# A change to a kernel

A Trainium2 kernel in raw Bass. Each change is traced through the code before it is run; then its result is given, and at the end why.

## The inputs

From the reference program:

~~~python
kernel_name = 'mk_adaln_attn_ffn_d2_seqx_r8_e5ee10'
~~~

The reference program's inputs, by name, type and shape:

~~~text
x: float32 [4, 256, 256]
fside_BxSxS_0: float32 [4, 256, 256]
cond_512: float32 [4, 64]
L0_cond_w: float32 [256]
L0_cond_u: float32 [256]
L0_attn_Wq: float32 [3072, 256]
L0_attn_Wk: float32 [3072, 256]
L0_attn_Wv: float32 [2048, 256]
L0_attn_Wo: float32 [256, 2048]
L0_cond2_w: float32 [256]
L0_cond2_u: float32 [256]
L0_ffn_w1: float32 [1024, 256]
L0_ffn_b1: float32 [1024]
L0_ffn_gamma: float32 [1024]
L0_ffn_beta: float32 [1024]
L0_ffn_w2: float32 [256, 1024]
L0_ffn_b2: float32 [256]
L1_cond_w: float32 [256]
L1_cond_u: float32 [256]
L1_attn_q_a_w: float32 [192, 256]
L1_attn_q_a_ln_w: float32 [192]
L1_attn_q_b_w: float32 [3072, 192]
L1_attn_kv_a_w: float32 [128, 256]
L1_attn_kv_a_ln_w: float32 [64]
L1_attn_kv_b_w: float32 [4096, 64]
L1_attn_o_w: float32 [256, 2048]
L1_attn_idx_wq_b_w: float32 [2048, 192]
L1_attn_idx_wk_w: float32 [128, 256]
L1_attn_idx_kn_w: float32 [128]
L1_attn_idx_kn_b: float32 [128]
L1_attn_idx_wproj_w: float32 [16, 256]
L1_cond2_w: float32 [256]
L1_cond2_u: float32 [256]
L1_ffn_W_up: float32 [1024, 256]
L1_ffn_W_gate: float32 [1024, 256]
L1_ffn_W_down: float32 [256, 1024]
~~~

## The kernel

This version passes the check below. Parts that the changes do not touch are left out, as marked.

~~~python
from contextlib import ExitStack
import numpy as np
import concourse.bass as bass
from concourse import mybir
F32 = mybir.dt.float32
F32R = mybir.dt.float32r
BF16 = mybir.dt.bfloat16
ACT = mybir.ActivationFunctionType
ALU = mybir.AluOpType
AX = mybir.AxisListType
P = 128
B, T, C = 4, 256, 256
N = B * T
# ... lines 14 to 17 left out
DN, DR = 128, 64
# ... lines 19 to 22 left out
HALF = N // 2
MAGIC = 12582912.0
SWAP = [p ^ 16 for p in range(32)]
class Chain:
    def __init__(self, eng, sem):
        self.eng, self.sem, self.n, self.reg, self.k = eng, sem, 0, None, 0
# ... lines 29 to 37 left out
    def loop(self, reg, start, k):
        self.at, self.reg, self.k, self.start = self.n, reg, k, start
        self.n -= start * k
    def close(self, rounds):
        took = self.n + self.start * self.k - self.at
        assert took == self.k, f"the body takes {took} steps"
        self.n, self.reg = self.at + rounds * self.k, None
def pick(t, at, cols):
    if isinstance(at, int):
        return t[:, at, cols]
    return t[:, bass.ds(at, 1), cols].rearrange("p a n -> p (a n)")
def adaln_block(nc, a, out, stop=None, dbgo=None):
    ctx = ExitStack()
    def sem(name):
        return ctx.enter_context(nc.semaphore(name))
    total = nc.sbuf_usable_end
    base0 = (nc.sbuf_base + 63) // 64 * 64
    class Arena:
        def __init__(self, at):
            self.at = at
# ... lines 58 to 64 stand in the diff
        keep = Arena(base0)
        gtok = keep("gtok", [P, 3 * KC, NT, P])
        xtok = keep("xtok", [P, NT, C])
        yhi = keep("yhi", [P, KC, N], F32R)
# ... lines 69 to 78 stand in the diff
        ew = keep("ew", [P, 4 * KC])
        w1q = keep("w1q", [P, KC, F], BF16)
        w2q = keep("w2q", [P, NF, C], BF16)
        wsum = keep("wsum", [P, 8])
        wmean = keep("wmean", [P, 8])
        wrec = keep("wrec", [P, 8])
        half = keep("half", [P, 4])
        clipc = keep("clipc", [P, 2])
        m = Arena(keep.at)
        tabc = m("tabc", [P, HALF])
        tabs = m("tabs", [P, HALF])
        kt = m("kt", [P, KC, N])
        ek = m("ek", [P, KC, N])
        ekv = m("ekv", [P, KC, N])
        gbuf = [m(n, [P, HALF]) for n in ("nf", "nb", "df", "db", "euk", "dd")]
        nb, db = gbuf[1], gbuf[3]
        gg = m("gg", [P, HALF])
        wst, whi, wlo = ([m(f"{n}{x}", [P, KC, 384], F32 if n == "wst" else F32R) for x in range(2)]
                         for n in ("wst", "whi", "wlo"))
        wvst = m("wvst", [P, KC, 256])
        wvhi = m("wvhi", [P, KC, 256], F32R)
# ... lines 100 to 111 stand in the diff
        rsh = [m(f"rsh{x}", [P, HALF]) for x in range(2)]
        negm = [m(f"negm{x}", [P, 2]) for x in range(2)]
        sums = [m(f"sums{x}", [P, 2]) for x in range(2)]
        rsum = [m(f"rsum{x}", [P, 2]) for x in range(2)]
        pre = Arena(at)
        xt = pre("xt", [P, KC, N])
        y32 = pre("y32", [P, KC, N])
        gbuf2 = [pre(n + "2", [P, HALF]) for n in ("nf", "nb", "df", "db", "euk", "dd")]
        assert pre.at <= at_end
        def gate_buffers(gu, prologue=False):
            return gbuf2 if prologue and gu % 2 else gbuf
        R0 = keep.at
        e = Arena(R0 + 4096)
        wtern = [e(f"wtern{x}", [P, 2048]) for x in range(2)]
# ... lines 126 to 131 stand in the diff
        ikt = k2("ikt", [P, N])
        vl = k2("vl", [P, NT, KVR])
        iw = k2("iw", [P, NT, H])
        wabs = k2("wabs", [P, 2, H * KVR])
        wvo = k2("wvo", [P, PAIRS, C])
        at2 = k2.at
        hw = Arena(at2)("hw", [P, H, 576])
        q2 = Arena(at2)
        qrhi = q2("qrhi", [P, 2, N], F32R)
        qrlo = q2("qrlo", [P, 2, N], F32R)
        e = Arena(hw_end := at2 + H * 576 * 4)
# ... lines 143 to 151 left out
        e = Arena(hw_end)
        wfst = Arena(R0)("wfst", [P, KC, 464])
        f_ = Arena(R0 + 4096)
        wfhi = f_("wfhi", [P, KC, 464], F32R)
        wflo = f_("wflo", [P, KC, 464], F32R)
        ropec, ropes = (f_(n, [P, 2, DR]) for n in ("ropec", "ropes"))
# ... lines 158 to 168 left out
        rp = f_("rp", [P, 4, DR])
        fs = [f_(f"fs{x}", [P, 32]) for x in range(2)]
        assert f_.at <= R0 + 32 * 1024, f_.at - R0
        i1 = Arena(R0 + 32 * 1024)
        tabc1, tabs1 = (i1(n, [P, HALF]) for n in ("tabc1", "tabs1"))
# ... lines 174 to 176 left out
        assert i1.at <= R0 + 42 * 1024, i1.at - R0
        i1 = Arena(R0)
        tabc2, tabs2 = (i1(n, [P, HALF]) for n in ("tabc2", "tabs2"))
        it1 = [i1(f"it{x}", [P, HALF]) for x in range(2)]
        ish = [i1(f"ish{x}", [P, HALF]) for x in range(2)]
        acc = i1("acc", [P, NT, T])
        ust = i1("ust", [P, 2048])
        assert i1.at <= R0 + 32 * 1024, i1.at - R0
        i2 = Arena(q2.at)
        iq = [i2(f"iq{x}", [P, N]) for x in range(2)]
        rl = [i2(f"rl{x}", [P, 384]) for x in range(4)]
        top8 = i2("top8", [P, NT, 8])
        biasb = i2("biasb", [P, NT, T], BF16)
        causb = i2("causb", [P, 2, T], BF16)
        p1 = [i2(f"p1{x}", [P, 384]) for x in range(2)]
        pt1 = [i2(f"pt1{x}", [P, 384]) for x in range(2)]
        ot1 = i2("ot1", [P, N])
        negm1 = [i2(f"negm1{x}", [P, 2]) for x in range(2)]
        sums1 = [i2(f"sums1{x}", [P, 2]) for x in range(2)]
# ... lines 196 to 201 stand in the diff
        silu = [j1(f"silu{x}", [P, HALF]) for x in range(2)]
        h32 = [j1(f"h32{x}", [P, HALF]) for x in range(2)]
        xo = [j1(f"xo{x}", [P, 2 * C]) for x in range(2)]
# ... lines 205 to 211 stand in the diff
        out_bank = ps[7]
        up_bank, gate_bank, down_bank = ps[0:2], ps[2:4], ps[4:6]
        qturn = [ps[x][:, 0:C // 2].bitcast(BF16) for x in range(2)]
        turn2 = ps[2][:, :].bitcast(BF16)
        ffn1 = [[ps[3], ps[4]], [ps[5], ps[6]]]
        ffn2 = [ps[7], ps[7]]
        fturn, fproj, fout = ps[0:2], ps[2:4], ps[4:6]
# ... lines 219 to 225 left out
        s_euk, s_scan, s_dd, s_sums, s_gg, s_gused = (sem(n) for n in (
# ... lines 227 to 230 left out
        s_chunk, s_free = sem("chunk_ready"), [sem(f"chunk_bank{x}_free") for x in range(2)]
        s_qk, s_rope, s_v = sem("qk_ready"), sem("rope_ready"), sem("v_ready")
        s_shuf, s_t2 = sem("rope_swapped"), sem("rope_sin_ready")
# ... lines 234 to 239 stand in the diff
        s_pause = sem("pause")
        phase = sem("phase_done")
        in_e, in_hw, in_f, in_i, in_i2 = (sem("in_" + n) for n in ("e", "hw", "f", "i", "i2"))
        in_t0 = [sem(f"in_tern{k}") for k in range(2)]
        s_abs, s_tot, s_wscale, s_round, s_tern = (sem(n) for n in (
# ... lines 245 to 262 left out
        j_abs, j_tot, j_scale, j_round, j_tern = (sem("j_" + n) for n in ("abs", "total", "scale", "rounded", "ternary"))
# ... lines 264 to 267 left out
        def barrier(eng, k):
            eng.drain().then_inc(phase, 1)
# ... lines 270 to 308 left out
        NGATED = 6
# ... lines 310 to 332 left out
        def _(sp):
            sp.dma_start(par[:, :, :], a["par"]).then_inc(in_par, 16)
            sp.dma_start(condb[:, :, :], a["cond"]).then_inc(in_par, 16)
# ... lines 336 to 354 left out
            sp.wait_ge(s_gused, 2 * NGATED + 1)
            sp.wait_ge(s_rev, 2 * NGATED + 1)
# ... lines 357 to 421 left out
                    sp.dma_start(out[:, bass.ds(n * 4 + 2 * x, 2), :], xo[x][:, :].rearrange("p (t c) -> p t c", t=2)).then_inc(j_out[x], 16)
            for x in range(2):
                sp.wait_ge(j_out[x], 16 + 16 * NT // 4)
# ... lines 425 to 431 stand in the diff
            ch.wait()
            for t in (ident, identb):
                gp.affine_select(out=t[:, :], in_=t[:, :], compare_op=ALU.not_equal, fill=1.0, base=0,
                                 pattern=[[-1, P]], channel_multiplier=1).then_inc(s_const, 1)
            def gate_sums(gu, kcols, prologue=False):
                nf, nb, df, db, euk, dd = gate_buffers(gu, prologue)
                gp.wait_ge(s_scan, gu + 1)
                ch.did(gp.tensor_tensor(nf[:, :], nf[:, :], nb[:, :], ALU.add))
                ch.did(gp.tensor_tensor(df[:, :], df[:, :], db[:, :], ALU.add))
# ... lines 441 to 443 left out
                ch.did(gp.tensor_tensor(nf[:, :], nf[:, :], nb[:, :], ALU.add))
                gp.tensor_tensor(df[:, :], df[:, :], dd[:, :], ALU.add).then_inc(s_sums, 1)
            def split_w(x, hd):
                gp.wait_ge(s_whi, hd + 1)
                gp.tensor_tensor(wlo[x][:, :, :], wst[x][:, :, :], whi[x][:, :, :].bitcast(F32), ALU.subtract).then_inc(s_wlo, 1)
            def split_wv(i):
                gp.wait_ge(s_wvhi, i + 1)
                gp.tensor_tensor(wvlo[:, :, :], wvst[:, :, :], wvhi[:, :, :].bitcast(F32), ALU.subtract).then_inc(s_wvlo, 1)
            def rope_sin(rn):
                for w in range(2):
                    gp.wait_ge(s_shuf, rn + w + 1)
                    gp.tensor_tensor(rsh[w][:, :], rsh[w][:, :], tabs[:, :], ALU.mult).then_inc(s_t2, 1)
            gp.wait_ge(in_k, 16)
            for gu in range(2 * KC):
                bh, c = divmod(gu, KC)
                gate_sums(gu, kt[:, c, bh * HALF:(bh + 1) * HALF], True)
                if gu == 0:
                    split_w(0, 0)
                    split_wv(0)
            gp.wait_ge(in_tab, 32)
            rope_sin(0)
            split_w(1, 1)
            def body(i, g, last):
                rope_sin(i * 4 + 2)
                if g:
                    gate_sums(i * 2 + 4, pick(kt, i % 2, slice(0, HALF)))
                if not last:
                    split_w(0, i * 2 + 2)
                    split_wv(i + 1)
                    rope_sin(i * 4 + 4)
                if g:
# ... lines 475 to 480 stand in the diff
                return
            ch.step(gp.memset(wabs[QR - P:P, 1, :], 0.0))
            gp.wait_ge(in_e, 64)
            def steps(t, x, on):
                if on(1):
                    gp.wait_ge(e_ve, t)
                    gp.tensor_tensor(sm[1 - x][:, 9:10], sm[1 - x][:, 8:9], half[:, 0:1], ALU.pow).then_inc(e_rstd, 1)
                if on(2):
                    gp.tensor_tensor(xb[x][:, :], pick(xtok, t - 2, slice(0, C)), b2b[:, :], ALU.add).then_inc(e_xb, 1)
                if on(1):
                    gp.wait_ge(e_z, t)
                    ch.step(gp.tensor_tensor(hb[1 - x][:, :], hb[1 - x][:, :], gamb[:, :], ALU.mult))
                    gp.tensor_tensor(hb[1 - x][:, :], hb[1 - x][:, :], betb[:, :], ALU.add).then_inc(e_beta, 1)
# ... lines 494 to 497 left out
            gp.tensor_tensor(wflo[:, :, :], wfst[:, :, :], wfhi[:, :, :].bitcast(F32), ALU.subtract).then_inc(f_wlo, 1)
            barrier(gp, 2)
            def fsteps(t, x, on):
                if on(1):
                    gp.wait_ge(f_bn, t)
                    gp.tensor_tensor(fs[1 - x][:, 12:15], fs[1 - x][:, 8:11], half[:, 0:3], ALU.pow).then_inc(f_rstd, 1)
            skewed(gp, fsteps)
            def split_q(n, x):
                gp.wait_ge(q_whi, n + 1)
                gp.tensor_tensor(wilo[x][:, :, :], wi[x][:, :, :], wihi[x][:, :, :].bitcast(F32), ALU.subtract).then_inc(q_wlo, 1)
            split_q(0, 0)
            split_q(1, 1)
            barrier(gp, 3)
            if stop == 25:
# ... lines 512 to 517 stand in the diff
                                 pattern=[[0, B], [-1, T]], channel_multiplier=1).then_inc(i_init, 1)
                gp.affine_select(out=causb[:, qt, :], in_=causb[:, qt, :], compare_op=ALU.is_ge, fill=-1e9, base=qt * P,
                                 pattern=[[-1, T]], channel_multiplier=1).then_inc(i_init, 1)
            def rope_q(n, x, w, tab, first=False):
# ... lines 522 to 525 left out
                gp.tensor_tensor(iq[x][:, w * HALF:(w + 1) * HALF], ish[w][:, :], it1[w][:, :], ALU.add).then_inc(q_ready, 1)
# ... lines 527 to 550 left out
            for k in range(3):
                gp.wait_ge(j_clip, 2 * k + 2)
                gp.tensor_scalar(wt[k][:, :], uround[:, :], -1.0, 1.0, ALU.mult, ALU.add).then_inc(j_tern, 1)
# ... lines 554 to 561 left out
            with gp.Fori(0, 2) as n:
                for f in range(NF):
                    gp.wait_ge(j_hhi, n * NF + (f + 1))
                    gp.tensor_tensor(hlo[:, f, :], h32[f % 2][:, :], hhi[:, f, :].bitcast(F32), ALU.subtract).then_inc(j_hlo, 1)
        @block.scalar
        def _(act):
# ... lines 568 to 580 left out
            def split_w(x, hd):
                act.wait_ge(in_w[x], (hd - x) * 8 + 16)
                act.wait_ge(s_wused, hd + 1)
                act.activation(whi[x][:, :, :], wst[x][:, :, :], ACT.Copy).then_inc(s_whi, 1)
            def split_wv(i):
                act.wait_ge(in_wv, i * 16 + 16)
                act.wait_ge(s_wvused, i + 1)
                act.activation(wvhi[:, :, :], wvst[:, :, :], ACT.Copy).then_inc(s_wvhi, 1)
            def copy_chunk(g, bank, dst, done, scale=1.0, src=None):
                act.wait_ge(s_chunk, g + 1)
                src = chunk_bank[bank][:, :] if src is None else src
                act.activation(dst, src, ACT.Copy, scale=scale).then_inc(done, 1)
                act.drain().then_inc(s_free[bank], 1)
            QS = DN ** -0.5
            def qkv_chunk(g, bank, x, kind, w):
                if kind == "q":
                    copy_chunk(g, bank, qn[x][:, w * HALF:(w + 1) * HALF], s_qk, QS)
                elif kind == "k":
# ... lines 599 to 604 stand in the diff
                    last = act.activation(pr[par_][:, q, :], score_bank[par_][:, q * T:(q + 1) * T], ACT.Exp,
                                          bias=negm[par_][:, q:q + 1], accum_out=sums[par_][:, q:q + 1])
                last.then_inc(s_exp, 1)
            def upper_y(gu):
                bh, c = divmod(gu, KC)
                cols = slice(bh * HALF, (bh + 1) * HALF)
                act.wait_ge(s_y, gu + 1)
                act.activation(yhi[:, c, cols], y32[:, c, cols], ACT.Copy).then_inc(s_yhi, 1)
# ... lines 613 to 629 left out
                first_chunk(n)
            upper_y(2)
            first_chunk(3)
# ... lines 633 to 641 stand in the diff
                for src, r in ((ekv, nb), (ek, db)):
                    act.activation(r[:, :], pick(src, ci, slice(bh * HALF, (bh + 1) * HALF)), ACT.Copy)
                act.drain().then_inc(s_rev, 1)
            gate_copy(4, 0, 0)
            def ternary_abs(k):
# ... lines 647 to 649 left out
                act.activation(wround[:, :], wtern[k][:, :], ACT.Abs, accum_out=wsum[:, k:k + 1]).then_inc(s_abs, 1)
            def ternary_round(k):
# ... lines 652 to 655 left out
                act.activation(wround[:, :], wtern[k][:, :], ACT.Copy, bias=MAGIC, scale=wrec[:, k:k + 1]).then_inc(s_round, 1)
            def body(i, g, last):
                for h, (front, tail) in enumerate(chunks(g, last)):
                    for s in range(4):
# ... lines 660 to 671 left out
                        for kind, w in front[s]:
                            gi, bank = chunk_at(i, h, kind, w), bank_at(i, h, kind, w)
                            if kind in "qk":
                                qkv_chunk(gi, bank, 1 - h, kind, w)
# ... lines 676 to 681 stand in the diff
                            gate_copy(i * 2 + (5 + h), i % 2 if h == 0 else (i + 1) % 2, 1 - h)
                        for kind, w in tail[s]:
                            if kind == "v":
# ... lines 685 to 689 left out
            def latent_copy(n):
                act.wait_ge(s_hw, n + 1)
                bank = ps[n % 2]
                if n < 4:
                    k, g8 = n % 2, n // 2
                    rows = P if k == 0 else QR - P
                    act.activation(wabs[0:rows, k, g8 * 512:(g8 + 1) * 512], bank[0:rows, :], ACT.Copy).then_inc(s_hwc, 1)
                else:
                    act.activation(wvo[:, 2 * (n - 4):2 * (n - 4) + 2, :].rearrange("p a b -> p (a b)"), bank[:, :], ACT.Copy).then_inc(s_hwc, 1)
            def steps(t, x, on):
                if isinstance(t, int) and t == NT:
                    act.wait_ge(in_f, 16 * 7)
                    act.activation(wfhi[:, :, :], wfst[:, :, :], ACT.Copy).then_inc(f_w, 1)
                if on(0):
                    act.wait_ge(e_scale, t + 1)
                    act.activation(y[x][:, :], y[x][:, :], ACT.Copy, bias=MAGIC, scale=sm[x][:, 2:3]).then_inc(e_qm, 1)
# ... lines 706 to 708 left out
                if on(0):
                    act.wait_ge(e_qt, t + 1)
                    act.activation(yqt[x][:, :, :].rearrange("p a b -> p (a b)"), qturn[x][:, 0:C], ACT.Copy).then_inc(e_qtc, 1)
# ... lines 712 to 715 left out
                if on(2):
                    act.wait_ge(e_scale2, t - 1)
                    act.activation(hb[x][:, :], hb[x][:, :], ACT.Copy, bias=MAGIC, scale=sm[x][:, 18:19]).then_inc(e_qm2, 1)
                if on(2):
                    act.wait_ge(e_qt2, t - 1)
                    act.activation(hqt[x][:, :, :].rearrange("p a b -> p (a b)"), turn2[:, :], ACT.Copy).then_inc(e_qtc2, 1)
# ... lines 722 to 729 left out
            def fsteps(t, x, on):
                o = 1 - x
                if on(0):
                    act.activation(fsg[x][:, :], pick(xtok, t, slice(0, C)), ACT.Sigmoid).then_inc(f_sig, 1)
# ... lines 734 to 737 left out
                if on(0):
                    act.wait_ge(f_yt, t + 1)
                    act.activation(fyhi[x][:, :, :].rearrange("p a b -> p (a b)"), fturn[x][:, 0:C], ACT.Copy).then_inc(f_hi, 1)
                if on(3):
# ... lines 742 to 746 left out
                    act.drain().then_inc(f_hi2, 1)
                if on(1):
                    act.wait_ge(f_rstd, t)
                    act.activation(qrs[o][:, :], fp[o][:, 0:QR], ACT.Copy, scale=fs[o][:, 12:13]).then_inc(f_qrs, 1)
                    act.activation(pick(iw, t - 1, slice(0, H)), fp[o][:, 448:464], ACT.Copy, scale=H ** -0.5).then_inc(f_free, 1)
                    act.wait_ge(f_ki, t)
                    act.activation(pick(vl, t - 1, slice(0, KVR)), ki[o][:, 0:KVR], ACT.Copy).then_inc(f_vl, 1)
            skewed(act, fsteps)
            def split_q(n, x):
                act.wait_ge(in_q[x], (n - x) * 8 + 16)
                act.wait_ge(q_wused, n + 1)
                act.activation(wihi[x][:, :, :], wi[x][:, :, :], ACT.Copy).then_inc(q_whi, 1)
# ... lines 759 to 765 left out
            def stage_q(m, x):
                act.wait_ge(in_q[x], (m - x) * 8 + 16 + 8 * H)
                act.wait_ge(q_wlo, m + (H - 1))
                act.activation(wi[x][:, :, 0:KVR], pick_k(wabs, m), ACT.Copy).then_inc(q_abs, 1)
# ... lines 770 to 783 left out
            def weight_abs(k):
                act.wait_ge(in_u, 16 * k + 16)
                act.activation(wt[k][:, :], ust[:, :], ACT.Abs, accum_out=wsum[:, 2 + k:3 + k]).then_inc(j_abs, 1)
            def weight_round(k):
# ... lines 788 to 790 left out
                act.activation(uround[:, :], ust[:, :], ACT.Copy, bias=MAGIC, scale=wrec[:, 2 + k:3 + k]).then_inc(j_round, 1)
# ... lines 792 to 813 left out
            def turned_copy(u, x):
                act.wait_ge(a_turn, u + 1)
                act.activation(pt1[x][:, :], turn_bank[:, 0:384], ACT.Copy).then_inc(a_pt, 1)
            def out_copy(u, h, s):
                rows = slice(h * 64, h * 64 + 64)
                act.wait_ge(a_pv, u + 1)
                act.activation(ot1[rows, s * T:(s + 1) * T], pv_bank[s % 2][rows, 0:T], ACT.Copy).then_inc(a_o, 1)
# ... lines 821 to 840 left out
            for g in range(4):
                act.wait_ge(j_yt, g + 1)
                act.activation(yhi[:, :, g * T:(g + 1) * T], ps[g][:, :].rearrange("p (c n) -> p c n", c=KC), ACT.Copy).then_inc(j_hi, 1)
            with act.Fori(0, 2) as n:
                for f in range(NF + 1):
# ... lines 846 to 848 left out
                    if f > 0:
                        act.wait_ge(j_h, n * NF + f)
                        act.activation(hhi[:, f - 1, :], h32[(f - 1) % 2][:, :], ACT.Copy).then_inc(j_hhi, 1)
        @block.vector
        def _(dve):
# ... lines 854 to 858 left out
            dve.tensor_reduce(tf[:, :], condb[:, :, :], AX.X, ALU.add).then_inc(s_tf, 1)
# ... lines 860 to 887 left out
            def gate_ukmin(lc, ci, bh, bufs=gbuf):
                euk = bufs[4]
                u = par[:, 1, lc:lc + 1] if isinstance(lc, int) else par[:, 1, bass.ds(lc, 1)]
                dve.tensor_scalar(euk[:, :], pick(kt, ci, slice(bh * HALF, (bh + 1) * HALF)), u, 30.0,
                                  ALU.add, ALU.min).then_inc(s_ukmin, 1)
            def gate_dd(gu, ci, bh, bufs=gbuf):
# ... lines 894 to 896 left out
                dve.tensor_tensor(dd[:, :], euk[:, :], pick(ek, ci, s), ALU.subtract).then_inc(s_dd, 1)
# ... lines 898 to 906 left out
            def rope_front(g, bank, w):
                dve.wait_ge(s_chunk, g + 1)
                dve.tensor_tensor(rt1[w][:, :], chunk_bank[bank][:, :], tabc[:, :], ALU.mult)
                dve.stream_shuffle(rsh[w][:, :], chunk_bank[bank][:, :], SWAP).then_inc(s_shuf, 1)
                dve.drain().then_inc(s_free[bank], 1)
            def gated_y(gu):
                bh, c = divmod(gu, KC)
                dve.wait_ge(s_sig, 1)
                for b in range(2 * bh, 2 * bh + 2):
                    cs = slice(b * T, (b + 1) * T)
                    dve.scalar_tensor_tensor(y32[:, c, cs], xt[:, c, cs], gate[:, b:b + 1], y32[:, c, cs], ALU.mult, ALU.mult)
                dve.drain().then_inc(s_y, 1)
            def lower_y(gu):
                bh, c = divmod(gu, KC)
                cs = slice(bh * HALF, (bh + 1) * HALF)
                dve.wait_ge(s_yhi, gu + 1)
                dve.tensor_tensor(ylo[:, c, cs], y32[:, c, cs], yhi[:, c, cs].bitcast(F32), ALU.subtract).then_inc(s_ylo, 1)
            for gu in range(2 * KC + 2):
# ... lines 925 to 936 left out
                if 0 < gu <= 2 * KC:
                    bh, c = divmod(gu - 1, KC)
                    z = gate_buffers(gu - 1, True)
                    gate_den(gu - 1, z)
                    gate_reciprocal(0, z)
# ... lines 942 to 952 stand in the diff
                                  AX.X, ALU.max, negate=True).then_inc(s_negmax, 1)
            def normalise(u, par_):
                dve.wait_ge(s_exp, u + 1)
                ch.step(dve.reciprocal(rsum[par_][:, :], sums[par_][:, :]))
# ... lines 957 to 966 stand in the diff
                dve.wait_ge(s_tot, 1)
                for k in range(2):
                    ch.step(dve.tensor_scalar(wmean[:, k:k + 1], ps[7][:, k:k + 1], 1.0 / (C * F), 1e-5, ALU.mult, ALU.max))
                    dve.reciprocal(wrec[:, k:k + 1], wmean[:, k:k + 1]).then_inc(s_wscale, 1)
            def ternary_clip(k):
                dve.wait_ge(s_round, k + 1)
                ch.step(dve.tensor_scalar(wround[:, :], wround[:, :], -MAGIC, 1.0, ALU.add, ALU.min))
                dve.tensor_scalar((w1q, w2q)[k][:, :, :].rearrange("p a b -> p (a b)"), wround[:, :], -1.0, None, ALU.max).then_inc(s_tern, 1)
            def body(i, g, last):
                for h, (front, tail) in enumerate(chunks(g, last)):
                    rn = i * 4 + (2 + 2 * h)
                    ropes = ("r", 0) in front[0]
                    for s in range(4):
# ... lines 980 to 985 left out
                        if ropes and s == 0:
# ... lines 987 to 990 left out
                        if more:
                            normalise(u + 1, (s + 1) % 2)
# ... lines 993 to 1000 stand in the diff
                                dve.wait_ge(s_chunk, chunk_at(i, h, kind, w) + 1)
                                xs = xtok[:, 2 * w:2 * w + 2, :].rearrange("p a b -> p (a b)")
                                dve.tensor_tensor(xs, chunk_bank[bank][:, :], xs, ALU.add).then_inc(s_x1, 1)
                                dve.drain().then_inc(s_free[bank], 1)
# ... lines 1005 to 1008 left out
                        if g:
# ... lines 1010 to 1015 left out
                            if s == 2:
                                gate_reciprocal(1)
                                dve.wait_ge(s_gused, i * 2 + (1 + h))
# ... lines 1019 to 1024 left out
            def quant_scale(src, s_, at, done):
                ch.step(dve.tensor_reduce(s_[:, at:at + 1], src, AX.X, ALU.max, apply_absolute_value=True))
                ch.step(dve.tensor_scalar(s_[:, at + 1:at + 2], s_[:, at:at + 1], 1e-5, 1.0 / 127.0, ALU.max, ALU.mult))
                dve.reciprocal(s_[:, at + 2:at + 3], s_[:, at + 1:at + 2]).then_inc(done, 1)
# ... lines 1029 to 1035 left out
            def steps(t, x, on):
                o = 1 - x
                if on(0):
                    dve.wait_ge(e_sig, t + 1)
                    ch.step(gated(y[x][:, :], pick(sga, t, slice(0, C)), t, 0, tile_batch(t), 0))
# ... lines 1041 to 1048 left out
                if on(0):
                    dve.wait_ge(e_qm, t + 1)
                    dve.tensor_scalar(yq[x][:, :], y[x][:, :], -MAGIC, None, ALU.add).then_inc(e_q, 1)
                if on(1):
# ... lines 1053 to 1058 left out
                    dve.tensor_scalar(sm[o][:, 8:9], sm[o][:, 7:8], 1e-5, None, ALU.add).then_inc(e_ve, 1)
                if on(3):
# ... lines 1061 to 1063 left out
                    dve.scalar_tensor_tensor(pick(xtok, t - 3, slice(0, C)), ffn2[o][:, 0:C], sm[o][:, 19:20], xb[o][:, :],
                                             ALU.mult, ALU.add).then_inc(e_x2, 1)
# ... lines 1066 to 1071 left out
                if on(2):
                    dve.wait_ge(e_qm2, t - 1)
                    dve.tensor_scalar(hq[x][:, :], hb[x][:, :], -MAGIC, None, ALU.add).then_inc(e_q2, 1)
# ... lines 1075 to 1080 left out
            def fsteps(t, x, on):
# ... lines 1082 to 1085 left out
                if on(1):
# ... lines 1087 to 1096 left out
                    dve.tensor_scalar(s_[:, 10:11], s_[:, 3:4], 1e-6, None, ALU.add).then_inc(f_bn, 1)
                if on(0):
                    dve.wait_ge(f_hi, t + 1)
                    dve.tensor_tensor(fylo[x][:, :, :].rearrange("p a b -> p (a b)"), fturn[x][:, 0:C],
                                      fyhi[x][:, :, :].rearrange("p a b -> p (a b)").bitcast(F32), ALU.subtract).then_inc(f_lo, 1)
# ... lines 1102 to 1108 left out
                if on(1):
# ... lines 1110 to 1125 left out
                    dve.tensor_tensor(rb, r4[2], r4[3], ALU.add).then_inc(f_ki, 1)
# ... lines 1127 to 1137 left out
            def accumulate(n, s):
                dve.wait_ge(i_relu, n * 4 + (s + 5))
                dve.wait_ge(i_acc, n * 8 + (2 * s + 2))
                for q, (cols, width) in enumerate(((slice(0, P), P), (slice(P, 384), T))):
                    tt = 2 * s + q
                    wcol = iw[:, tt, n:n + 1] if isinstance(n, int) else iw[:, tt, bass.ds(n, 1)]
                    dve.scalar_tensor_tensor(acc[:, tt, 0:width], rl[s][:, cols], wcol, acc[:, tt, 0:width],
                                             ALU.mult, ALU.add).then_inc(i_acc, 1)
# ... lines 1146 to 1165 left out
            for r in range(TOPK // 8):
# ... lines 1167 to 1172 left out
                if r % 3 == 0:
                    k = r // 3
                    c0 = slice(2 + k, 3 + k)
                    dve.wait_ge(j_tot, k + 1)
# ... lines 1177 to 1182 left out
            def negmax1(u, x):
# ... lines 1184 to 1187 left out
                dve.drain().then_inc(a_negmax, 1)
# ... lines 1189 to 1195 left out
            def add_out(i, w):
                dve.wait_ge(a_out, i * 4 + (w + 1))
                xs = xtok[:, 2 * w:2 * w + 2, :].rearrange("p a b -> p (a b)")
                dve.tensor_tensor(xs, out_bank[:, :], xs, ALU.add).then_inc(a_x, 1)
# ... lines 1200 to 1227 left out
            for g in range(4):
                dve.wait_ge(j_hi, g + 1)
                cols = slice(g * T, (g + 1) * T)
                dve.tensor_tensor(ylo[:, :, cols], ps[g][:, :].rearrange("p (c n) -> p c n", c=KC),
                                  yhi[:, :, cols].bitcast(F32), ALU.subtract).then_inc(j_lo, 1)
            dve.sem_inc(j_x, 1)
            with dve.Fori(0, 2) as n:
# ... lines 1235 to 1240 left out
                for x in range(2):
# ... lines 1242 to 1244 left out
                    dve.scalar_tensor_tensor(xo[x][:, :], down_bank[x][:, :], wmean[:, 4:5], xs, ALU.mult, ALU.add).then_inc(j_x, 1)
        @block.tensor
        def _(pe):
            pe.sem_inc(s_free[0], 1)
            pe.sem_inc(s_free[1], 1)
            pe.sem_inc(s_gused, 1)
            pe.wait_ge(s_const, 2)
            PASSES = ((whi, yhi), (wlo, yhi), (whi, ylo))
            def project(g, bank, uses, x, kind, w, pair=None):
                pe.wait_ge(s_free[bank], uses + 1)
                out_ = chunk_bank[bank]
                if kind in "qkr":
                    mt = "qkr".index(kind)
                    n = 0
                    for c in range(KC):
                        for wt, yt in PASSES:
                            last = pe.matmul(out_[:, :], wt[x][:, c, mt * P:(mt + 1) * P], yt[:, c, w * HALF:(w + 1) * HALF],
# ... lines 1262 to 1272 left out
                elif kind == "o":
                    for j in range(2):
                        tt = 2 * w + j
                        for h in range(2):
                            wh = pick(wo, pair * 2 + h, slice(0, C))
                            last = pe.matmul(out_[:, j * 256:(j + 1) * 256], ot[:, h, tt * P:(tt + 1) * P], wh,
                                             start=(h == 0), stop=(h == 1))
                else:
                    for q in range(4):
                        last = pe.transpose(out_[:, q * P:(q + 1) * P], gg[:, q * P:(q + 1) * P], ident[:, :])
                last.then_inc(s_chunk, 1)
            def scores(u, hd, x, b):
                pe.wait_ge(s_qk, hd * 4 + (2 if b < 2 else 4))
                pe.wait_ge(s_rope, hd * 2 + (1 if b < 2 else 2))
                bank = score_bank[b % 2]
                for q in range(2):
# ... lines 1289 to 1295 stand in the diff
                for k in range(2):
                    for q in range(2):
                        last = pe.transpose(turn_bank[:, k * T + q * P:k * T + (q + 1) * P],
                                            pr[par_][:, q, k * P:(k + 1) * P], ident[:, :])
# ... lines 1300 to 1309 left out
            for n, (kind, w) in enumerate(FIRST_CHUNKS):
                pe.wait_ge(s_ylo, KC * (w if kind in "rqk" else w // 2) + KC)
                if n == 8:
                    pe.drain().then_inc(s_wused, 1)
                    scores(0, 0, 0, 0)
                project(n, n % 2, n // 2, 0, kind, w)
            pe.drain().then_inc(s_wvused, 1)
# ... lines 1317 to 1323 stand in the diff
                        if h == 1:
                            pe.wait_ge(s_wvlo, i + 2)
                    for s in range(4):
# ... lines 1327 to 1332 left out
                        for kind, w in front[s]:
# ... lines 1334 to 1338 left out
                            if kind == "g":
                                pe.drain().then_inc(s_gused, 1)
                            if (kind, w) == ("k", 1):
                                pe.drain().then_inc(s_wused, 1)
                        pv(u, i, h, s)
                        for kind, w in tail[s]:
# ... lines 1345 to 1347 left out
                            if (kind, w) == ("v", 3):
                                pe.drain().then_inc(s_wvused, 1)
# ... lines 1350 to 1353 left out
            def latent_products(n):
# ... lines 1355 to 1357 left out
                bank = ps[n % 2]
                if n < 4:
                    k, g8 = n % 2, n // 2
                    rows = P if k == 0 else QR - P
                    for j in range(8):
                        hd = 8 * g8 + j
                        last = pe.matmul(bank[0:rows, j * 64:(j + 1) * 64], hw[:, hd, k * P:k * P + rows], hw[:, hd, QR:QR + 64],
# ... lines 1365 to 1428 left out
            def project_q(n, x, w, first=False):
# ... lines 1430 to 1432 left out
                cols = slice(w * HALF, (w + 1) * HALF)
# ... lines 1434 to 1439 left out
                if w == 1:
                    pe.drain().then_inc(q_wused, 1)
            def index_scores(n, x, s):
                pe.wait_ge(q_ready, n * 2 + (1 if s < 2 else 2))
                pe.wait_ge(i_relu, n * 4 + (s + 1))
                bank = iscore[s]
                pe.matmul(bank[:, 0:P], iq[x][:, s * T:s * T + P], ikt[:, s * T:s * T + P], start=True, stop=True)
                pe.matmul(bank[:, P:384], iq[x][:, s * T + P:(s + 1) * T], ikt[:, s * T:(s + 1) * T], start=True,
# ... lines 1448 to 1463 left out
            def scores1(u, n, x, s, first=False):
# ... lines 1465 to 1467 left out
                bank = score_bank[s % 2]
                for q, (c0, width) in enumerate(((0, P), (P, T))):
                    pe.matmul(bank[:, c0:c0 + width], iq[x][:, s * T + q * P:s * T + (q + 1) * P], kct[:, s * T:s * T + width],
                              start=True, stop=False)
                    last = pe.matmul(bank[:, c0:c0 + width], identb[:, :], biasb[:, 2 * s + q, 0:width], start=False, stop=True)
# ... lines 1473 to 1479 stand in the diff
                bank = pv_bank[s % 2]
                pe.matmul(bank[rows, 0:T], vl[:, 2 * s, :], pt1[s % 2][:, 0:T], start=True, stop=False)
                pe.matmul(bank[rows, P:T], vl[:, 2 * s + 1, :], pt1[s % 2][:, T:384], start=False, stop=True).then_inc(a_pv, 1)
            def attention_body(i, first, last):
                for h in range(2):
                    n = i * 2 + (H + h)
                    for s in range(4):
# ... lines 1487 to 1495 left out
                        for c, cols in enumerate((slice(0, P), slice(P, T), slice(T, 384))):
                            t_ = pe.transpose(turn_bank[:, c * P:(c + 1) * P], p1[s % 2][:, cols], ident[:, :])
# ... lines 1498 to 1506 left out
            def project_out(i, w):
# ... lines 1508 to 1510 left out
                for j in range(2):
                    tt = 2 * w + j
                    last = pe.matmul(out_bank[:, j * C:(j + 1) * C], ot1[:, tt * P:(tt + 1) * P], pick(wvo, i, slice(0, C)),
# ... lines 1514 to 1642 left out
~~~

## The check

Each version is built for the chip and then run in the instruction-level simulator with its race detector on. The run must end, and the outputs must be finite and agree with the reference within bounds. A version can fail by a data race, a semaphore race, a deadlock, NaN or inf, wrong values, a read of memory that it has not written, or a refusal by the build. The simulator fills memory that was never written with NaN and refuses most reads of bytes that still belong to an earlier tile.

## Change 1, to the kernel above

~~~diff
--- before.py
+++ after.py
@@ -58,7 +58,7 @@
         def __call__(self, name, shape, dt=F32):
             size = int(np.prod(shape[1:])) * (2 if dt == BF16 else 4)
             t = nc.alloc_sbuf_tensor_at(name, shape, dt, offset=self.at)
-            self.at += (size + 63) // 64 * 64
+            self.at += (size + 31) // 32 * 32
             assert self.at <= total, (name, self.at, total)
             return t
     with ctx:
@@ -69,10 +69,8 @@
         ylo = keep("ylo", [P, KC, N], F32R)
         ident = keep("ident", [P, P])
         identb = keep("identb", [P, P], BF16)
-        ones = keep("ones", [P, P])
         par = keep("par", [P, 2, 4 * KC])
         decay = keep("decay", [P, 4 * KC, B])
-        condb = keep("condb", [P, B, 64])
         tf = keep("tf", [P, B])
         dfac = keep("dfac", [P, B])
         gate = keep("gate", [P, B])
@@ -100,12 +98,15 @@
         wvlo = m("wvlo", [P, KC, 256], F32R)
         wo = m("wo", [P, H, C])
         at = m.at
-        qn, kn, qr, kr = ([None, m(f"{n}1", [P, N])] for n in ("qn", "kn", "qr", "kr"))
+        qn, kn = ([None, m(f"{n}1", [P, N])] for n in ("qn", "kn"))
+        qr, kr = ([None, m(f"{n}1", [P, N], F32R)] for n in ("qr", "kr"))
         ot = m("ot", [P, 2, N])
         pt = [m(f"pt{x}", [P, 2, T]) for x in range(2)]
         at_end = m.at
-        for n, t in (("qn", qn), ("kn", kn), ("qr", qr), ("kr", kr)):
-            t[0] = m(f"{n}0", [P, N])
+        for n, t, dt in (("qn", qn, F32), ("kn", kn, F32), ("qr", qr, F32R), ("kr", kr, F32R)):
+            t[0] = m(f"{n}0", [P, N], dt)
+        rlow = m("rlow", [P, N], F32R)
+        condb = Arena(m.at)("condb", [P, B, 64])
         v = m("v", [P, NT, 256])
         pr = [m(f"pr{x}", [P, 2, T]) for x in range(2)]
         rt1 = [m(f"rt{x}", [P, HALF]) for x in range(2)]
@@ -126,6 +127,7 @@
         wround = e("wround", [P, 2048])
         b1b, gamb, betb = (e(n, [P, F]) for n in ("b1b", "gamb", "betb"))
         b2b = e("b2b", [P, C])
+        ones0 = e("ones0", [P, P])
         assert e.at <= R0 + 42 * 1024
         k2 = Arena(R0 + 42 * 1024)
         kct = k2("kct", [P, N])
@@ -196,6 +198,7 @@
         rsum1 = [i2(f"rsum1{x}", [P, 2]) for x in range(2)]
         wt = [i2(f"wt{k}", [P, 2048], F32R) for k in range(3)]
         uround = i2("uround", [P, 2048])
+        ones1 = i2("ones1", [P, P])
         j1 = Arena(R0)
         jsg = j1("jsg", [P, NT, C])
         jy = j1("jy", [P, NT, C])
@@ -205,7 +208,7 @@
         j2 = Arena(R0 + 48 * 1024)
         hhi = j2("hhi", [P, NF, HALF], F32R)
         hlo = j2("hlo", [P, NF, HALF], F32R)
-        assert j2.at <= i2.at - 4 * 8192 and j1.at <= R0 + 48 * 1024
+        assert j2.at <= i2.at - 4 * 8192 - 512 and j1.at <= R0 + 48 * 1024
         ps = [ctx.enter_context(nc.psum_tensor(f"ps{i}", [P, 512], F32)) for i in range(8)]
         chunk_bank, score_bank, turn_bank, pv_bank = ps[0:2], ps[2:4], ps[4], ps[5:7]
         iscore = ps[2:6]
@@ -234,6 +237,7 @@
         s_scores, s_negmax, s_exp, s_norm = (sem(n) for n in ("scores_ready", "negmax_ready", "exp_ready", "probs_ready"))
         s_turn, s_pt, s_pv, s_o = (sem(n) for n in ("probs_turned", "pt_ready", "pv_ready", "o_ready"))
         s_x1 = sem("x1_added")
+        s_rsum, s_rhi, s_ones = sem("rope_summed"), sem("rope_upper"), sem("ones_ready")
         s_gtok = sem("gtok_ready")
         s_rev = sem("backward_sources_copied")
         s_out = sem("stored")
@@ -425,7 +429,7 @@
         @block.gpsimd
         def _(gp):
             ch = Chain(gp, pch)
-            for t, val in ((ident, 0.0), (identb, 0.0), (ones, 1.0), (half, -0.5)):
+            for t, val in ((ident, 0.0), (identb, 0.0), (half, -0.5)):
                 ch.did(gp.memset(t[:, :], val))
             ch.did(gp.memset(clipc[:, 0:1], 1.0 - MAGIC))
             ch.did(gp.memset(clipc[:, 1:2], 2.0))
@@ -475,6 +479,9 @@
                     gate_sums(i * 2 + 5, pick(kt, i % 2, slice(HALF, N)))
                 if not last:
                     split_w(1, i * 2 + 3)
+                if last:
+                    gp.wait_ge(s_gused, 2 * NGATED + 1)
+                    gp.memset(ones0[:, :], 1.0).then_inc(s_ones, 1)
             pairs(gp, body, ch, 8)
             barrier(gp, 1)
             if stop == 1:
@@ -512,6 +519,7 @@
                 return
             ch.did(gp.memset(acc[:, :, :], 0.0))
             ch.did(gp.memset(causb[:, :, :], 0.0))
+            gp.memset(ones1[:, :], 1.0).then_inc(s_ones, 1)
             ch.wait()
             for qt in range(2):
                 gp.affine_select(out=acc[:, qt::2, :], in_=acc[:, qt::2, :], compare_op=ALU.is_ge, fill=-3e38, base=qt * P,
@@ -599,6 +607,17 @@
                     copy_chunk(g, bank, kn[x][:, w * HALF:(w + 1) * HALF], s_qk)
                 else:
                     copy_chunk(g, bank, v[:, 2 * w:2 * w + 2, :].rearrange("p a b -> p (a b)"), s_v)
+            def rope_upper(rn, x, w):
+                act.wait_ge(s_rsum, rn + w + 1)
+                s = slice(w * HALF, (w + 1) * HALF)
+                lo, hi = slice(0, DR), slice(DR, P)
+                act.activation(qr[x][lo, s], rt1[w][lo, :], ACT.Copy)
+                act.activation(kr[x][hi, s], rt1[w][hi, :], ACT.Copy)
+                if x == 0:
+                    act.activation(qr[x][hi, s], rt1[w][lo, :], ACT.Copy)
+                else:
+                    act.activation(kr[x][lo, s], rt1[w][hi, :], ACT.Copy)
+                act.drain().then_inc(s_rhi, 1)
             def exps(u, par_):
                 act.wait_ge(s_negmax, u + 1)
                 for q in range(2):
@@ -633,9 +652,11 @@
             first_chunk(4)
             upper_y(3)
             split_w(1, 1)
+            rope_upper(0, 0, 0)
             for n in range(5, FIRST):
                 first_chunk(n)
                 if n == 7:
+                    rope_upper(0, 0, 1)
                     exps(0, 0)
             def gate_copy(gu, ci, bh):
                 act.wait_ge(s_sums, gu)
@@ -676,6 +697,8 @@
                             if kind == "g":
                                 dst = gtok[:, bass.ds(i, 1), 4 * h:4 * h + 4, :].rearrange("p l t n -> p (l t) n")
                                 copy_chunk(gi, bank, dst, s_gtok, src=chunk_bank[bank][:, :].rearrange("p (t n) -> p t n", t=4))
+                        if s in (1, 2) and not (last and h == 1):
+                            rope_upper(i * 4 + (2 + 2 * h), 1 - h, s - 1)
                         act.wait_ge(s_pv, u + 1)
                         act.activation(ot[:, h, s * T:(s + 1) * T], pv_bank[s % 2][:, 0:T], ACT.Copy).then_inc(s_o, 1)
                         if g and s == 3:
@@ -942,11 +965,18 @@
                     gate_reciprocal(1, z)
                     ch.step(gate_factor(y32[:, c, bh * HALF:(bh + 1) * HALF], z))
                     gated_y(gu - 1)
-            def rope_back(rn, x, w):
+            def rope_back(rn, w):
                 dve.wait_ge(s_t2, rn + w + 1)
+                dve.tensor_tensor(rt1[w][:, :], rt1[w][:, :], rsh[w][:, :], ALU.add).then_inc(s_rsum, 1)
+            def rope_lower(rn, x, w):
+                dve.wait_ge(s_rhi, rn + w + 1)
                 s = slice(w * HALF, (w + 1) * HALF)
-                dve.tensor_tensor(qr[x][0:DR, s], rt1[w][0:DR, :], rsh[w][0:DR, :], ALU.add)
-                dve.tensor_tensor(kr[x][0:DR, s], rt1[w][DR:P, :], rsh[w][DR:P, :], ALU.add).then_inc(s_rope, 1)
+                lo, hi = slice(0, DR), slice(DR, P)
+                q_lower = rlow[hi, s] if x == 0 else qr[x][hi, s]
+                k_lower = kr[x][lo, s] if x == 0 else rlow[lo, s]
+                dve.tensor_tensor(q_lower, rt1[w][lo, :], qr[x][lo, s].bitcast(F32), ALU.subtract)
+                dve.tensor_tensor(k_lower, rt1[w][hi, :], kr[x][hi, s].bitcast(F32), ALU.subtract)
+                dve.drain().then_inc(s_rope, 1)
             def negmax(u, par_):
                 dve.wait_ge(s_scores, u + 1)
                 dve.tensor_reduce(negm[par_][:, :], score_bank[par_][:, :].rearrange("p (q k) -> p q k", q=2),
@@ -957,10 +987,12 @@
                 for q in range(2):
                     last = dve.tensor_scalar(pr[par_][:, q, :], pr[par_][:, q, :], rsum[par_][:, q:q + 1], None, ALU.mult)
                 last.then_inc(s_norm, 1)
-            rope_back(0, 0, 0)
+            rope_back(0, 0)
             rope_front(5, 1, 1)
+            rope_lower(0, 0, 0)
+            rope_back(0, 1)
             negmax(0, 0)
-            rope_back(0, 0, 1)
+            rope_lower(0, 0, 1)
             normalise(0, 0)
             dve.wait_ge(in_wo, 32)
             def ternary_scales():
@@ -993,8 +1025,10 @@
                         if ropes and s == 0:
                             rope_front(chunk_at(i, h, "r", 1), bank_at(i, h, "r", 1), 1)
                         if ropes and s == 1:
-                            rope_back(rn, 1 - h, 0)
-                            rope_back(rn, 1 - h, 1)
+                            rope_back(rn, 0)
+                            rope_back(rn, 1)
+                        if ropes and s >= 2:
+                            rope_lower(rn, 1 - h, s - 2)
                         for kind, w in front[s] + tail[s]:
                             if kind == "o":
                                 bank = bank_at(i, h, kind, w)
@@ -1289,7 +1323,9 @@
                     qs = slice(b * T + q * P, b * T + (q + 1) * P)
                     ks = slice(b * T, (b + 1) * T)
                     pe.matmul(bank[:, q * T:(q + 1) * T], qn[x][:, qs], kn[x][:, ks], start=True, stop=False)
-                    last = pe.matmul(bank[:, q * T:(q + 1) * T], qr[x][0:DR, qs], kr[x][0:DR, ks], start=False, stop=True)
+                    pe.matmul(bank[:, q * T:(q + 1) * T], qr[x][:, qs], kr[x][:, ks], start=False, stop=False)
+                    low = (rlow[DR:P, qs], kr[x][DR:P, ks]) if x == 0 else (qr[x][0:DR, qs], rlow[0:DR, ks])
+                    last = pe.matmul(bank[:, q * T:(q + 1) * T], low[0], low[1], start=False, stop=True)
                 last.then_inc(s_scores, 1)
             def turn(u, par_):
                 pe.wait_ge(s_norm, u + 1)
@@ -1317,7 +1353,8 @@
             def body(i, g, last):
                 if last:
                     pe.wait_ge(s_abs, 2)
-                    pe.matmul(ps[7][:, 0:2], ones[:, :], wsum[:, 0:2], start=True, stop=True).then_inc(s_tot, 1)
+                    pe.wait_ge(s_ones, 1)
+                    pe.matmul(ps[7][:, 0:2], ones0[:, :], wsum[:, 0:2], start=True, stop=True).then_inc(s_tot, 1)
                 for h, (front, tail) in enumerate(chunks(g, last)):
                     if not (last and h == 1):
                         pe.wait_ge(s_wlo, i * 2 + (2 + h))
@@ -1473,7 +1510,8 @@
                 last.then_inc(q_scores, 1)
             for k in range(3):
                 pe.wait_ge(j_abs, k + 1)
-                pe.matmul(out_bank[:, 2 + k:3 + k], ones[:, :], wsum[:, 2 + k:3 + k], start=True, stop=True).then_inc(j_tot, 1)
+                pe.wait_ge(s_ones, 2)
+                pe.matmul(out_bank[:, 2 + k:3 + k], ones1[:, :], wsum[:, 2 + k:3 + k], start=True, stop=True).then_inc(j_tot, 1)
             scores1(0, H, 0, 0, True)
             def pv1(u, h, s):
                 rows = slice(h * 64, h * 64 + 64)
~~~

### Trace

1. Hunks in order.
   - Arena rounding goes from 64 to 32 bytes.
   - `ones` and `condb` leave `keep`.
   - `qr`, `kr` become F32R, `rlow` [P,N] F32R is added, and `condb` is laid over the start of `v`.
   - `ones0` joins the `e` arena and `ones1` joins `i2`; the `j2` assert moves by 512 bytes.
   - Semaphores `s_rsum`, `s_rhi`, `s_ones` are added.
   - GpSimd drops the `ones` memset, writes `ones0` at the end of its last body and `ones1` later.
   - ACT gains `rope_upper`; DVE splits `rope_back` into `rope_back` and `rope_lower`.
   - PE `scores` uses a 128-row product plus a 64-row product.
   - PE's two users of `ones` now wait on `s_ones`.

2. Space. From the shapes, with F = 1024, KC = 2, NT = 8, H = 16:
   - `keep` is 49152 + 512 + 256 + 64 + 128 + 96 + 32 + 8192 + 96 + 64 = 58592.
   - `m` up to `at` is 4096 + 24576 + 12288 + 2048 + 18432 + 6144 + 16384 = 83968.
   - Then come 28672 (x=1 tiles, `ot`, `pt`), 16384 (x=0 tiles), 4096 (`rlow`), 8192 (`v`), 4096, 4096, 4096 and 192. The `m` part is 153792 and the sum is 212384.

   The Trainium skill gives about 208 KiB usable, or 212992, which leaves 608 bytes less the base offset. The base is not printed, so this is tight but not shown to fail. `pre` needs 8192 + 8192 + 12288 = 28672 against 28672 available, so its assert holds. `e` ends at R0 + 4096 + 16384 + 8192 + 12288 + 1024 + 512 = R0 + 42496, under R0 + 43008.

3. `condb` over `v`. Does a `v` copy overwrite `condb` before it is read? DVE's `tensor_reduce(tf, condb)` increments `s_tf`. The `v` copies wait on `s_chunk`. PE's chunks wait on `s_ylo`, which follows `gated_y` and its wait on `s_sig`. The gate is derived from `tf`, so the printed part of the chain orders the read first. The lines between `s_tf` and `s_sig` are left out.

4. Algebra of the split, x = 0. ACT writes qhi to `qr[lo]` and `qr[hi]`, and khi to `kr[hi]`. DVE writes klo to `kr[lo]` and qlo to `rlow[hi]`. The 128-row product is qhi·klo + qhi·khi, and the `low` product is qlo·khi. For x = 1, `kr[lo]` and `kr[hi]` hold khi, `qr[lo]` is qhi, `qr[hi]` is qlo and `rlow[lo]` is klo. That gives qhi·khi + qlo·khi + qhi·klo. Both cases give the three wanted terms. Each DVE subtraction has both inputs starting at the same partition (0 or 64), so they share a quadrant.

5. Prologue ordering. DVE: `rope_back(0,0)`, `rope_front(5,1,1)`, `rope_lower(0,0,0)`. ACT runs `rope_upper(0,0,0)` after `split_w(1,1)` on `s_rsum >= 1` and gives `s_rhi` 1. DVE's `rope_lower` waits for 1. `rope_back(0,1)` gives `s_rsum` 2, and ACT reaches `rope_upper(0,0,1)` after chunk 7. PE's `scores(0,0,0,0)` sits before chunk 8 and needs `s_rope >= 1`, given by `rope_lower(0,0,0)`. DVE's `negmax(0,0)` waits on those scores, and `rope_lower(0,0,1)` comes after. No cycle appears here.

6. `ones0` bytes lie at R0 + 41984 to R0 + 42496. In `m`, `gg` is R0 + 40960 to R0 + 43008, so they alias. GpSimd waits `s_gused >= 2 * NGATED + 1` = 13. PE gives one at the start and one per `g` chunk, 12 in all, so the value 13 follows the last read of `gg`. The memory order is closed by that wait.

7. Who sets `s_ones` to 1, and what must come first? GpSimd's last body (i = 7), in queue order:
   - `rope_sin(i * 4 + 2)` = `rope_sin(30)`;
   - the `if g` and `if not last` blocks;
   - the wait on `s_gused`;
   - `gp.memset(ones0[:, :], 1.0).then_inc(s_ones, 1)`.

   `rope_sin(30)` executes `gp.wait_ge(s_shuf, rn + w + 1)` for 31 and 32.

8. Who brings `s_shuf` to 31 and 32? Only `rope_front` on DVE increments it, two per head. Head 0 gives 2. Each body gives two for head 2i+1 and, unless last, two for head 2i+2. Before i = 7 that is 2 + 7·4 = 30. So 31 and 32 belong to head 15, with rn = 7·4 + 2 = 30, the DVE value for h = 0 of the last body.

   `rope_front` waits `s_chunk` for the `("r", 0)` and `("r", 1)` chunks, at `chunk_at(i, h, "r", 1)`. These are projected by PE inside the h loop of body 7, from `front[s]`. This agrees with PE's weight wait in that loop: `s_wlo >= i * 2 + (2 + h)` = 16, the sixteenth head.

9. What does PE do before that loop? In the last body its first lines are `pe.wait_ge(s_abs, 2)`, then `pe.wait_ge(s_ones, 1)`, then the `ps[7]` matmul; only then `for h, (front, tail) in enumerate(...)`. A wait on PE's stream holds the instructions after it. The resulting chain:
   - PE waits for `s_ones` = 1 from GpSimd.
   - GpSimd waits for `s_shuf` = 31 from DVE.
   - DVE waits for the `r` chunk from PE.

10. Can another increment break the cycle? The only other one on `s_ones` is the `ones1` memset, which comes after `barrier(gp, 3)` on the same GpSimd stream. Could head 15's `r` chunks be made in body 6? There h = 1 makes head 14 (rn = 6·4 + 4 = 28), and `s_shuf` ends at 30. The prologue only makes head 0. The old code had no such wait, because `ones` was written in GpSimd's opening instructions, ahead of the `s_const` increments that PE waits for at its start. Nothing releases the cycle.

11. Remaining places. For `ones1`, the memset's `s_ones` would be 2 before PE's product, and its bytes come after `uround` in `i2`. The loop `rope_upper` at s = 1, 2 follows `rope_back` at DVE's s = 1, and `rope_lower` at s = 2, 3 follows it; that order looks consistent.

12. Weighing. The space margin depends on an unseen base and is not shown to fail. The cycle of steps 7 to 10 is met on every schedule, at the start of the last head pair, before any output is stored. The forecast is a hang: PE, GpSimd and DVE wait on each other for ever.

Verdict before the run: it deadlocks (chance of passing: 4 in 100).

### Result

The version deadlocked.

~~~text
DeadlockException: Deadlock detected!
simulate(): machine quiescent with 26 timeline(s) still parked — deadlock:
  core 0 I-1378: parked on SemWait { wait: SyncWait { sync_type: semaphore, id: 142, ant_name: Some("negmax_ready"), wait_mode: sem_ge_imm, wait_value: Some(58), wait_reg: None }, receive_overhead_ns: 8 }
  core 0 I-2847: parked on SemWait { wait: SyncWait { sync_type: semaphore, id: 141, ant_name: Some("scores_ready"), wait_mode: sem_ge_imm, wait_value: Some(58), wait_reg: None }, receive_overhead_ns: 7 }
[cut]
~~~

## Trying a fix

Steps 7 to 10 found it. DVE's wait for `scores_ready` 58 and ACT's for `negmax_ready` 58 both need `scores` of u = 57, in body 7 behind PE's `s_ones` wait. PE's own line is cut. `ones0` must be filled before `rope_sin(30)`.

~~~diff
--- before.py
+++ after.py
@@ -469,4 +469,7 @@
             split_w(1, 1)
             def body(i, g, last):
+                if last:
+                    gp.wait_ge(s_gused, 2 * NGATED + 1)
+                    gp.memset(ones0[:, :], 1.0).then_inc(s_ones, 1)
                 rope_sin(i * 4 + 2)
                 if g:
@@ -480,7 +483,4 @@
                 if not last:
                     split_w(1, i * 2 + 3)
-                if last:
-                    gp.wait_ge(s_gused, 2 * NGATED + 1)
-                    gp.memset(ones0[:, :], 1.0).then_inc(s_ones, 1)
             pairs(gp, body, ch, 8)
             barrier(gp, 1)
~~~

The memset now needs only `s_gused` 13. The twelve `g` chunks fill the six slots of `gtok` in bodies 0 to 5, so PE gives that count before body 7, and the cycle opens. The wait still keeps the write behind the last read of `gg`. Counts and bytes are unchanged. What remains is a fault hidden by the hang, in the last body or in `ones1`, whose neighbours in time are partly left out. Chance of passing: 88 in 100.

The patched version passed the check.

The run confirms that the earlier fill opens the cycle; it was not run on a chip. The patch cures the fault and keeps the change whole. "The memset now needs only `s_gused` 13" is too narrow: GpSimd's queue also puts body 6 before it, through `split_w(1, 15)`, which waits for `s_whi` 16. That the `g` chunks lie "in bodies 0 to 5", and that PE calls `scores` of u = 57 in body 7, rests partly on left-out lines.

## Why change 1 failed

Waits on one engine's stream are met in written order, so a producer may not place a signal behind work that needs what the waiting engine does only after its wait. Before the change `ones` had its own bytes and GpSimd filled it in its opening instructions, ahead of the `s_const` increments that PE waits for at its start, so PE's product needed no such wait. A chip would hang too: the Trainium skill's page on debugging hangs lists unsatisfiable semaphore waits as a cause. Not run on a chip.

The trace in hindsight. The forecast was right, and steps 7 to 10 decided it; the counts 13, 30, 31 and 32 recount correctly. One link in step 9 fits the message loosely: "DVE waits for the `r` chunk from PE". DVE is likely parked in `negmax`, ahead of that chunk; PE still owes it, so the cycle stands. The order of `negmax` and `rope_front` in the body is in left-out lines. Step 2's F and H, step 3's link to `s_sig` and the loop order in step 11 also rest on left-out lines. That the failing version built and ran settles the space doubt of step 2, and the patched version supports steps 3, 4, 5 and 11, as far as the check reaches.

To carry over. When a change makes one engine wait for a signal from another, check that everything that comes before that signal on the producer's stream can finish without anything that comes after the wait on the waiting engine's stream.
